# A change to a kernel

A Trainium2 kernel in Tile. Each change is traced through the code before it is run; then its result is given, and at the end why.

## The inputs

From the reference program:

~~~python
kernel_name = 'mk_cond_seq_d2_seqx_r4_11c476'
~~~

The reference program's inputs, by name, type and shape:

~~~text
x: float32 [64, 64, 256]
cond_1024: float32 [64, 256]
mask_BxSxSx11_ik0: int32 [64, 64, 64, 11]
L0_cond_W_self: float32 [256, 512]
L0_cond_b_self: float32 [256]
L0_cond_w_bias: float32 [11]
L0_cond_b_bias: float32 []
L0_cond_Wq: float32 [2, 256, 256]
L0_cond_bq: float32 [2, 256]
L0_cond_Wk: float32 [2, 256, 256]
L0_cond_bk: float32 [2, 256]
L0_cond_Wout: float32 [2, 16, 16, 256]
L0_cond_bout: float32 [2, 256]
L1_cond_Wqkv: float32 [256, 768]
L1_cond_bqkv: float32 [768]
L1_cond_Wproj: float32 [256, 256]
L1_cond_bproj: float32 [256]
L1_cond_W1: float32 [256, 1024]
L1_cond_b1: float32 [1024]
L1_cond_W2: float32 [1024, 256]
L1_cond_b2: float32 [256]
L1_cond_Wt: float32 [256, 1536]
L1_cond_bt: float32 [1536]
L1_cond_g1: float32 [256]
L1_cond_be1: float32 [256]
L1_cond_g2: float32 [256]
L1_cond_be2: float32 [256]
~~~

## The kernel

This version passes the check below.

~~~python
from contextlib import ExitStack
import concourse.bass as bass
import concourse.tile as tile
from concourse import mybir
from concourse.bass import ds, ts
from concourse.masks import make_identity
from concourse._compat import with_exitstack
F32 = mybir.dt.float32
I32 = mybir.dt.int32
AF = mybir.ActivationFunctionType
ALU = mybir.AluOpType
AX = mybir.AxisListType
PSUM = bass.MemoryType.PSUM
DRAM = bass.MemoryType.DRAM
P = 128
B, N, D = 64, 64, 256
H, HD = 16, 16
M = 20
L = 11
MLP = 1024
GB = 8
GT = GB * N
NG = B // GB
NT = GT // P
NEG = -9000000000000000.0
EPS = 1e-5
SCALE = 0.25
_COLS = [
    ("b_self", 2), ("bq0", 2), ("bq1", 2), ("bk0", 2), ("bk1", 2),
    ("bq", 2), ("bk", 2), ("bv", 2), ("bproj", 2), ("b1", 8), ("b2", 2), ("bt", 12),
    ("g1", 2), ("be1", 2), ("g2", 2), ("be2", 2),
]
COL = {}
NCOL = 0
for _n, _c in _COLS:
    COL[_n] = NCOL
    NCOL += _c
@with_exitstack
def graph_attention_then_dit_block(
    ctx: ExitStack,
    tc: tile.TileContext,
    x: bass.AP,
    x_t: bass.AP,
    cond: bass.AP,
    adj: bass.AP,
    adj_t: bass.AP,
    vecs: bass.AP,
    w_self: bass.AP,
    w_bias: bass.AP,
    b_bias: bass.AP,
    wq: bass.AP,
    wk: bass.AP,
    wout: bass.AP,
    bout: bass.AP,
    wqkv: bass.AP,
    wproj: bass.AP,
    w1: bass.AP,
    w2: bass.AP,
    wt: bass.AP,
    out: bass.AP,
):
    nc = tc.nc
    ctx.enter_context(tc.manual_schedule())
    const = ctx.enter_context(tc.tile_pool(name="const", bufs=1))
    wpool = ctx.enter_context(tc.tile_pool(name="weights", bufs=1))
    gp = ctx.enter_context(tc.tile_pool(name="group", bufs=1))
    two = ctx.enter_context(tc.tile_pool(name="two", bufs=2))
    small = ctx.enter_context(tc.tile_pool(name="small", bufs=2))
    dram = ctx.enter_context(tc.tile_pool(name="scratch", bufs=2, space=DRAM))
    ps = ctx.enter_context(tc.tile_pool(name="ps", bufs=1, space=PSUM))
    def unit(name):
        return gp.tile([P, 512], F32, tag="u", name=name, bufs=8)
    turn = [0]
    ring = [4]
    def bank(name):
        turn[0] = (turn[0] + 1) % ring[0]
        return ps.tile([P, 512], F32, tag=f"s{turn[0]}", name=name)
    def pair(which, name):
        return ps.tile([P, 2, 512], F32, tag=which, name=name)
    class Group:
        pass
    groups = [Group() for _ in range(NG)]
    def load_x(g):
        G = groups[g]
        G.x = two.tile([P, NT, D], F32, tag="x_g", name="x_g")
        nc.sync.dma_start(G.x, x[ts(g, GT), :].rearrange("(j p) f -> p j f", p=P))
    def load_xT(g):
        G = groups[g]
        G.xT = gp.tile([P, 2, GT], F32, tag="xT", name="xT")
        nc.sync.dma_start(G.xT, x_t[:, ts(g, GT)].rearrange("(c p) t -> p c t", p=P))
    def load_adj(g):
        G = groups[g]
        G.adj = []
        for src in (adj[ts(g, GT), 0 : M * L], adj_t[ts(g, GT), :]):
            a_d = two.tile([P, NT, M * L], I32, tag="a_d", name="a_d")
            nc.sync.dma_start(a_d, src.rearrange("(j p) c -> p j c", p=P))
            G.adj.append(a_d)
    def load_w(name, src, k, n, eng):
        t = wpool.tile([P, k, n], F32, tag=name, name=name)
        eng.dma_start(t, src.rearrange("(k p) n -> p k n", p=P))
        return t
    w_self_sb = load_w("w_self", w_self[0:D], 2, D, nc.scalar)
    load_xT(0)
    vec = const.tile([P, NCOL], F32, name="vec")
    nc.scalar.dma_start(vec, vecs)
    cond_sb = unit("cond_sb")
    nc.sync.dma_start(cond_sb[0:B, 0:D], cond)
    load_x(0)
    w_self_q = unit("w_self_q").rearrange("p (k n) -> p k n", k=2)
    nc.scalar.dma_start(w_self_q, w_self[D : 2 * D].rearrange("(k p) n -> p k n", p=P))
    load_adj(0)
    wb = const.tile([P, L], F32, name="wb")
    nc.gpsimd.dma_start(wb, w_bias.partition_broadcast(P))
    bb = const.tile([P, 1], F32, name="bb")
    nc.gpsimd.dma_start(bb, b_bias.partition_broadcast(P))
    bout_sb = const.tile([4 * M, 2 * D], F32, name="bout_sb")
    nc.gpsimd.dma_start(bout_sb, bout.partition_broadcast(4 * M))
    wk_sb = [load_w(f"wk{d}", wk[d], 2, D, nc.scalar) for d in range(2)]
    wout_sb = load_w("wout", wout, 2, 2 * D, nc.scalar)
    wq_sb = [load_w(f"wq{d}", wq[d], 2, D, nc.scalar) for d in range(2)]
    def col(name, c):
        return vec[:, COL[name] + c : COL[name] + c + 1]
    ident = const.tile([P, P], F32, name="ident")
    make_identity(nc, ident)
    hmask = const.tile([P, 8], F32, name="hmask")
    nc.gpsimd.memset(hmask, SCALE)
    nc.gpsimd.affine_select(
        out=hmask, in_=hmask, pattern=[[-HD, 8]], compare_op=ALU.is_ge, fill=0.0, base=0, channel_multiplier=1
    )
    nc.gpsimd.affine_select(
        out=hmask, in_=hmask, pattern=[[HD, 8]], compare_op=ALU.is_ge, fill=0.0, base=HD - 1, channel_multiplier=-1
    )
    hmask4 = const.tile([P, 4], F32, name="hmask4")
    nc.gpsimd.tensor_tensor(hmask4, hmask[:, 0:4], hmask[:, 4:8], ALU.add)
    mhalf = const.tile([P, 2], F32, name="mhalf")
    nc.gpsimd.memset(mhalf, -0.5)
    vblk = const.tile([6 * M, GB, 3, 6 * HD], F32, name="vblk")
    nc.gpsimd.memset(vblk, 0.0)
    v1 = [const.tile([P, 2, 2, 8, 2, HD], F32, name=f"v1_{i}") for i in range(2)]
    for t in v1:
        nc.gpsimd.memset(t, 0.0)
    siluT = const.tile([P, 2, B], F32, name="siluT")
    qwT = const.tile([P, 2, B], F32, name="qwT")
    gate = const.tile([P, 4, B], F32, name="gate")
    amp1 = const.tile([P, 2, B], F32, name="amp1")
    off1 = const.tile([P, 2, B], F32, name="off1")
    amp2 = const.tile([P, 2, B], F32, name="amp2")
    off2 = const.tile([P, 2, B], F32, name="off2")
    def conditioning_of_self():
        pc = bank("pc")
        for c in range(2):
            nc.tensor.transpose(pc[:, ts(c, B)], cond_sb[0:B, ts(c, P)], ident[0:B, 0:B])
        condT = unit("condT")[:, 0 : 2 * B].rearrange("p (c b) -> p c b", c=2)
        nc.vector.tensor_copy(condT, pc[:, 0 : 2 * B].rearrange("p (c b) -> p c b", c=2))
        nc.scalar.activation(siluT, condT, AF.Silu)
        pq = bank("pqw")
        for c in range(2):
            for k in range(2):
                nc.tensor.matmul(
                    pq[:, ts(c, B)], w_self_q[:, k, ts(c, P)], condT[:, k, :], start=(k == 0), stop=(k == 1)
                )
        nc.vector.tensor_copy(qwT, pq[:, 0 : 2 * B].rearrange("p (c b) -> p c b", c=2))
    tp_of = {}
    def time_projection(t):
        wt_sb = unit("wt_sb").rearrange("p (k n) -> p k n", k=2)
        nc.sync.dma_start(wt_sb, wt[:, ts(t, 2 * P)].rearrange("(k p) n -> p k n", p=P))
        pt = bank("pt")
        for c in range(2):
            for k in range(2):
                nc.tensor.matmul(pt[:, ts(c, B)], wt_sb[:, k, ts(c, P)], siluT[:, k, :], start=(k == 0), stop=(k == 1))
        if t % 3 == 2:
            dst = gate[:, ts(t // 3, 2), :]
        else:
            dst = unit("tp")[:, 0 : 2 * B].rearrange("p (c b) -> p c b", c=2)
        c0 = COL["bt"] + 2 * t
        nc.vector.tensor_tensor(
            dst, pt[:, 0 : 2 * B].rearrange("p (c b) -> p c b", c=2),
            vec[:, c0 : c0 + 2].unsqueeze(2).to_broadcast([P, 2, B]), ALU.add,
        )
        tp_of[t] = dst
        if t % 3 == 1:
            amp, off, g_, be_ = ((amp1, off1, "g1", "be1"), (amp2, off2, "g2", "be2"))[t // 3]
            shift, scale = tp_of[t - 1], tp_of[t]
            for c in range(2):
                nc.vector.tensor_scalar(amp[:, c, :], scale[:, c, :], 1.0, col(g_, c), ALU.add, ALU.mult)
                nc.vector.tensor_scalar(off[:, c, :], scale[:, c, :], 1.0, col(be_, c), ALU.add, ALU.mult)
                nc.vector.tensor_tensor(off[:, c, :], off[:, c, :], shift[:, c, :], ALU.add)
    def nonzero_rows(g):
        G = groups[g]
        rs = small.tile([P, NT], F32, tag="rs", name="rs", bufs=1)
        nc.vector.tensor_reduce(rs, G.x, AX.X, ALU.add)
        G.nzb = gp.tile([P, GT], F32, tag="nzb", name="nzb")
        if g == 0:
            nzw = unit("nzw").rearrange("p (j n) -> p j n", j=NT)
            nc.vector.tensor_scalar(nzw, rs.unsqueeze(2).to_broadcast([P, NT, P]), 0.0, None, ALU.not_equal)
            pz = bank("pz")
            for j in range(NT):
                nc.tensor.matmul(pz[:, ts(j, P)], nzw[:, j, :], ident, start=True, stop=True)
            nc.scalar.copy(G.nzb, pz)
            return
        nz = small.tile([P, NT], F32, tag="nz", name="nz", bufs=1)
        nc.vector.tensor_scalar(nz, rs, 0.0, None, ALU.not_equal)
        nzd = dram.tile([GT], F32, tag="nzd", name="nzd")
        nc.sync.dma_start(nzd.rearrange("(j p) -> p j", p=P), nz)
        nc.sync.dma_start(G.nzb, nzd.partition_broadcast(P))
    def self_features(g, c):
        G = groups[g]
        if c == 0:
            G.sfT = two.tile([P, 2, GT], F32, tag="sfT", name="sfT")
            G.kv = gp.tile([P, 2, GB * M], F32, tag="kv", name="kv")
        tq = gp.tile([P, GT], F32, tag="tq", name="tq")
        nc.gpsimd.tensor_tensor(
            tq.rearrange("p (b n) -> p b n", n=N), G.nzb.rearrange("p (b n) -> p b n", n=N),
            qwT[:, c, ts(g, GB)].unsqueeze(2).to_broadcast([P, GB, N]), ALU.mult,
        )
        pf = bank("pf")
        for k in range(2):
            nc.tensor.matmul(pf, w_self_sb[:, k, ts(c, P)], G.xT[:, k, :], start=(k == 0), stop=(k == 1))
        nc.vector.scalar_tensor_tensor(G.sfT[:, c, :], pf, col("b_self", c), tq, ALU.add, ALU.add)
        nc.gpsimd.tensor_copy(
            G.kv[:, c, :].rearrange("p (b m) -> p b m", m=M),
            G.sfT[:, c, :].rearrange("p (b n) -> p b n", n=N)[:, :, 0:M],
        )
    def mask_step(g, i):
        G = groups[g]
        rows = NT * M
        d, what = divmod(i, 3)
        if i == 0:
            G.cnt = small.tile([P, 2 * rows], F32, tag="cnt", name="cnt", bufs=1)
            G.vb = small.tile([P, 2 * rows], F32, tag="vb", name="vb", bufs=1)
        a3 = G.adj[d].rearrange("p j (m l) -> p (j m) l", l=L) if d < 2 else None
        if d < 2 and what == 0:
            nc.vector.tensor_reduce(G.cnt[:, ts(d, rows)], a3, AX.X, ALU.add)
        elif d < 2 and what == 1:
            nc.vector.tensor_tensor(a3.bitcast(F32), a3, wb.unsqueeze(1).to_broadcast([P, rows, L]), ALU.mult)
        elif d < 2:
            nc.vector.tensor_reduce(G.vb[:, ts(d, rows)], a3.bitcast(F32), AX.X, ALU.add)
        else:
            G.keep = small.tile([P, 2, NT, M], F32, tag="keep", name="keep")
            keep_f = G.keep.rearrange("p d j m -> p (d j m)")
            nc.vector.tensor_scalar(keep_f, G.cnt, 0.0, None, ALU.is_gt)
            G.term = small.tile([P, 2, NT, M], F32, tag="term", name="term")
            term_f = G.term.rearrange("p d j m -> p (d j m)")
            nc.vector.tensor_scalar(term_f, keep_f, -1.0, -NEG, ALU.add, ALU.mult)
            nc.vector.scalar_tensor_tensor(term_f, G.vb, bb, term_f, ALU.add, ALU.add)
    def graph_v(g, h2):
        G = groups[g]
        if h2 == 0:
            G.vd = dram.tile([GB * M, 2 * D], F32, tag="vd", name="vd")
        pv = bank("pv")
        for k in range(2):
            nc.tensor.matmul(
                pv[0 : 4 * M, :], G.kv[:, k, ts(h2, 4 * M)], wout_sb[:, k, :], start=(k == 0), stop=(k == 1)
            )
        v_sb = small.tile([4 * M, 2 * D], F32, tag="v_sb", name="v_sb")
        nc.vector.tensor_tensor(v_sb, pv[0 : 4 * M, :], bout_sb, ALU.add)
        nc.sync.dma_start(G.vd[ts(h2, 4 * M), :], v_sb)
    def graph_v_spread(g):
        src = groups[g].vd.rearrange("(b m) (d f) -> d m b f", m=M, d=2)
        for r in range(3):
            n = (6 if r == 0 else 5) * HD
            first = 0 if r == 0 else (6 + 5 * (r - 1)) * HD
            for d in range(2):
                nc.sync.dma_start(vblk[ds((2 * r + d) * M, M), :, r, 0:n], src[d][:, :, ds(first, n)])
    def graph_k(g, d):
        G = groups[g]
        if d == 0:
            G.kT = gp.tile([P, NT, 2, 2, 2 * M], F32, tag="kT", name="kT")
        pk = bank("pk")
        for c in range(2):
            for k in range(2):
                nc.tensor.matmul(
                    pk[:, ts(c, GB * M)], wk_sb[d][:, k, ts(c, P)], G.kv[:, k, :], start=(k == 0), stop=(k == 1)
                )
        for c in range(2):
            nc.scalar.activation(
                G.kT[:, :, d, c, :], pk[:, ts(c, GB * M)].rearrange("p (j r) -> p j r", j=NT), AF.Identity,
                bias=col(f"bk{d}", c),
            )
    def graph_q(g, d, c):
        G = groups[g]
        if d == 0 and c == 0:
            G.qT = gp.tile([P, 2, 2, GT], F32, tag="qT", name="qT")
        pq = bank("pqT")
        for k in range(2):
            nc.tensor.matmul(pq, wq_sb[d][:, k, ts(c, P)], G.sfT[:, k, :], start=(k == 0), stop=(k == 1))
        nc.scalar.activation(G.qT[:, d, c, :], pq, AF.Identity, bias=col(f"bq{d}", c))
    class Tile:
        pass
    def graph_keys(g, j):
        G = groups[g]
        G.kblk = getattr(G, "kblk", {})
        kblk = G.kblk[j] = two.tile([P, 2, 2, 2, 4 * M], F32, tag="kblk", name="kblk")
        nc.gpsimd.tensor_tensor(
            kblk.rearrange("p d c s (h m) -> p (d c s) h m", h=4),
            G.kT[:, j].rearrange("p d c (s m) -> p (d c s) m", s=2).unsqueeze(2).to_broadcast([P, 8, 4, M]),
            hmask4.unsqueeze(1).unsqueeze(3).to_broadcast([P, 8, 4, M]), ALU.mult,
        )
    def graph_scores(g, j, which):
        G = groups[g]
        t = Tile()
        t.g, t.j = g, j
        t.pa = pair(which, "pa")
        kblk = G.kblk[j]
        for d in range(2):
            for c in range(2):
                for r in range(2):
                    for s in range(2):
                        nc.tensor.matmul(
                            t.pa[ts(s, N), r, ds((2 * d + c) * 4 * M, 4 * M)],
                            G.qT[ts(r, 64), d, c, ds(j * P + s * N, N)],
                            kblk[ts(r, 64), d, c, s, :], start=True, stop=True,
                        )
        return t
    def graph_masked(t):
        G, j = groups[t.g], t.j
        t.w = two.tile([P, H, 2, M], F32, tag="w", name="w")
        for d in range(2):
            nc.vector.tensor_tensor(
                t.w[:, :, d, :].rearrange("p (r h) m -> p r h m", r=2),
                t.pa[:, :, ts(d, 8 * M)].rearrange("p r (h m) -> p r h m", h=8),
                G.keep[:, d, j, :].unsqueeze(1).unsqueeze(1).to_broadcast([P, 2, 8, M]), ALU.mult,
            )
        nc.gpsimd.tensor_tensor(t.w, t.w, G.term[:, :, j, :].unsqueeze(1).to_broadcast([P, H, 2, M]), ALU.add)
    def graph_exp(t):
        wf = t.w.rearrange("p h d m -> p (h d) m")
        mx = small.tile([P, 2 * H], F32, tag="mx", name="mx")
        nc.vector.tensor_reduce(mx, wf, AX.X, ALU.max)
        nc.vector.tensor_tensor(wf, wf, mx.unsqueeze(2).to_broadcast([P, 2 * H, M]), ALU.subtract)
        nc.scalar.activation(wf, wf, AF.Exp)
    def graph_normal(t):
        wf = t.w.rearrange("p h d m -> p (h d) m")
        sm = small.tile([P, 2 * H], F32, tag="sm", name="sm")
        nc.vector.tensor_reduce(sm, wf, AX.X, ALU.add)
        nc.vector.reciprocal(sm, sm)
        nc.gpsimd.tensor_tensor(wf, wf, sm.unsqueeze(2).to_broadcast([P, 2 * H, M]), ALU.mult)
    def graph_turned(t):
        wT = t.wT = gp.tile([6 * M, 6, P], F32, tag="wT", name="wT")
        pa, pb = bank("pwa"), bank("pwb")
        for i in range(6):
            nh = 3 if i < 5 else 1
            nc.tensor.transpose(
                (pa if i < 4 else pb)[0 : 2 * nh * M, ts(i % 4, P)],
                t.w[:, ds(3 * i, nh)].rearrange("p h d m -> p (h d m)"), ident,
            )
        nc.scalar.copy(wT[:, 0:4, :], pa[0 : 6 * M, :].rearrange("p (i t) -> p i t", i=4))
        nc.scalar.copy(wT[:, 4, :], pb[0 : 6 * M, 0:P])
        nc.scalar.copy(wT[0 : 2 * M, 5, :], pb[0 : 2 * M, ts(1, P)])
    def graph_output(t, po):
        G, j, wT = groups[t.g], t.j, t.wT
        for c in range(2):
            nc.tensor.matmul(
                po[:, ts(c, P)], G.sfT[:, c, ts(j, P)], ident, start=(c == 0), stop=False, skip_group_check=True
            )
        for i in range(6):
            nh = 3 if i < 5 else 1
            for s in range(2):
                nc.tensor.matmul(
                    po[ts(s, N), ds(i * 3 * HD, nh * HD)], wT[0 : 2 * nh * M, i, ts(s, N)],
                    vblk[0 : 2 * nh * M, 2 * j + s, 0:nh, ts(i, HD)],
                    start=False, stop=(i == 5), skip_group_check=True,
                )
        if j == 0:
            G.x1 = two.tile([P, NT, D], F32, tag="x1", name="x1")
        nc.vector.scalar_tensor_tensor(G.x1[:, j, :], po[:, 0:D], 0.0, G.x[:, j, :], ALU.max, ALU.add)
    def norm_stats(key, xs, j):
        if j % 2 == 0:
            key.mv = getattr(key, "mv", {})
            key.mv[j // 2] = small.tile([P, 2, 2], F32, tag="mv", name="mv", bufs=3)
        st = small.tile([P, 6], F32, tag="st", name="st")
        nc.vector.bn_stats(st, xs[:, j, :])
        nc.vector.bn_aggr(key.mv[j // 2][:, j % 2, :], st)
    def norm_rstd(key, j2):
        key.rstd = small.tile([P, 2], F32, tag="rstd", name="rstd")
        nc.vector.tensor_scalar(key.rstd, key.mv[j2][:, :, 1], EPS, None, ALU.add)
        nc.gpsimd.tensor_tensor(key.rstd, key.rstd, mhalf, ALU.pow)
    def normed(key, xs, j2):
        key.xn = two.tile([P, 2, D], F32, tag="xn", name="xn")
        for i in range(2):
            nc.vector.tensor_scalar(
                key.xn[:, i, :], xs[:, 2 * j2 + i, :], key.mv[j2][:, i, 0:1], key.rstd[:, i : i + 1],
                ALU.subtract, ALU.mult,
            )
    def modulated(key, hT, j2, amp, off, g):
        pt = bank("phT")
        for c in range(2):
            for i in range(2):
                nc.tensor.transpose(pt[:, ds((2 * c + i) * P, P)], key.xn[:, i, ts(c, P)], ident)
        h4 = hT[:, :, ts(j2, 2 * P)].rearrange("p c (b n) -> p c b n", n=N)
        b4 = ds(g * GB + 4 * j2, 4)
        nc.vector.tensor_tensor(
            h4, pt.rearrange("p (c b n) -> p c b n", c=2, n=N),
            amp[:, :, b4].unsqueeze(3).to_broadcast([P, 2, 4, N]), ALU.mult,
        )
        nc.gpsimd.tensor_tensor(h4, h4, off[:, :, b4].unsqueeze(3).to_broadcast([P, 2, 4, N]), ALU.add)
    def new_hT(name):
        return gp.tile([P, 2, GT], F32, tag=name, name=name)
    def block_qk(g, i, c):
        G = groups[g]
        if i == 1 and c == 0:
            G.qk = gp.tile([P, 2, 2, GT], F32, tag="qk", name="qk")
        pp = bank("pqk")
        for k in range(2):
            nc.tensor.matmul(pp, wqkv_sb[:, k, ds(i * D + c * P, P)], G.hT[:, k, :], start=(k == 0), stop=(k == 1))
        nc.scalar.activation(G.qk[:, i, c, :], pp, AF.Identity, bias=col("bk" if i else "bq", c))
    def block_v(g, j2):
        pv = bank("pv1")
        for t in range(2):
            for k in range(2):
                nc.tensor.matmul(
                    pv[:, ts(t, D)], groups[g].hT[:, k, ts(2 * j2 + t, P)], wqkv_sb[:, k, 2 * D : 3 * D],
                    start=(k == 0), stop=(k == 1),
                )
        pv5 = pv.rearrange("p (t i r e) -> p t i r e", t=2, i=8, r=2)
        for r in range(2):
            for s in range(2):
                nc.scalar.copy(v1[j2][ts(r, N), s, :, :, r, :], pv5[ts(s, N), :, :, r, :])
    def block_keys(g, j):
        G = groups[g]
        G.kb = getattr(G, "kb", {})
        kb = G.kb[j] = two.tile([P, 2, 2, 4 * N], F32, tag="kb", name="kb")
        for c in range(2):
            nc.gpsimd.tensor_tensor(
                kb[:, c].rearrange("p s (h m) -> p s h m", h=4),
                G.qk[:, 1, c, ts(j, P)].rearrange("p (s m) -> p s m", s=2).unsqueeze(2).to_broadcast([P, 2, 4, N]),
                hmask4.unsqueeze(1).unsqueeze(3).to_broadcast([P, 2, 4, N]), ALU.mult,
            )
    def block_scores(g, j):
        G = groups[g]
        t = Tile()
        t.g, t.j = g, j
        t.pa = pair("pe", "psc")
        for c in range(2):
            for r in range(2):
                for s in range(2):
                    nc.tensor.matmul(
                        t.pa[ts(s, N), r, ts(c, 4 * N)], G.qk[ts(r, 64), 0, c, ds(j * P + s * N, N)],
                        G.kb[j][ts(r, 64), c, s, :], start=True, stop=True,
                    )
        return t
    def block_exp(t):
        pa3 = t.pa.rearrange("p r (h m) -> p (r h) m", m=N)
        mx = small.tile([P, H], F32, tag="mx1", name="mx1")
        nc.vector.tensor_reduce(mx, pa3, AX.X, ALU.max)
        t.pr = two.tile([P, H, N], F32, tag="pr", name="pr")
        nc.vector.tensor_tensor(t.pr, pa3, mx.unsqueeze(2).to_broadcast([P, H, N]), ALU.subtract)
        nc.scalar.activation(t.pr, t.pr, AF.Exp)
    def block_normal(t):
        sm = small.tile([P, H], F32, tag="sm1", name="sm1")
        nc.vector.tensor_reduce(sm, t.pr, AX.X, ALU.add)
        nc.vector.reciprocal(sm, sm)
        nc.gpsimd.tensor_tensor(t.pr, t.pr, sm.unsqueeze(2).to_broadcast([P, H, N]), ALU.mult)
    def block_turned(t):
        t.pT = gp.tile([P, 8, P], F32, tag="pT", name="pT")
        for q4 in range(2):
            pt = bank("ppT")
            for i in range(4):
                nc.tensor.transpose(
                    pt[:, ts(i, P)], t.pr[:, ts(q4 * 4 + i, 2), :].rearrange("p h m -> p (h m)"), ident
                )
            nc.scalar.copy(t.pT[:, ts(q4, 4), :], pt.rearrange("p (i t) -> p i t", i=4))
    def block_attended(t, pa):
        G, j = groups[t.g], t.j
        for c in range(2):
            for s in range(2):
                for i in range(4):
                    nc.tensor.matmul(
                        pa[ts(i, 32), ds(c * P + s * N, N)],
                        v1[j // 2][:, s, j % 2, 4 * c + i].rearrange("p r e -> p (r e)"),
                        t.pT[:, 4 * c + i, ts(s, N)], start=True, stop=True,
                        tile_position=(0, 32 * i),
                    )
        if j == 0:
            G.aoT = gp.tile([P, 2, GT], F32, tag="aoT", name="aoT")
        nc.vector.tensor_tensor(
            G.aoT[:, :, ts(j, P)], pa[:, 0 : 2 * P].rearrange("p (c t) -> p c t", c=2),
            vec[:, COL["bv"] : COL["bv"] + 2].unsqueeze(2).to_broadcast([P, 2, P]), ALU.add,
        )
    def gated(dst, py, bname, which, g, c):
        nc.vector.scalar_tensor_tensor(
            dst.rearrange("p (b n) -> p b n", n=N), py.rearrange("p (b n) -> p b n", n=N),
            col(bname, c), gate[:, 2 * which + c, ts(g, GB)].unsqueeze(2).to_broadcast([P, GB, N]),
            ALU.add, ALU.mult,
        )
    def block_proj(g, c):
        G = groups[g]
        py = bank("pproj")
        for k in range(2):
            nc.tensor.matmul(py, wproj_sb[:, k, ts(c, P)], G.aoT[:, k, :], start=(k == 0), stop=(k == 1))
        if c == 0:
            G.yT = []
        G.yT.append(unit("yT"))
        gated(G.yT[c], py, "bproj", 0, g, c)
    def residual(yT, dst, res, j2):
        pt = bank("pyT")
        for jj in range(2):
            for c in range(2):
                nc.tensor.transpose(pt[:, ds(jj * D + c * P, P)], yT[c][:, ts(2 * j2 + jj, P)], ident)
        nc.vector.tensor_tensor(
            dst[:, ts(j2, 2), :], pt.rearrange("p (j f) -> p j f", j=2), res[:, ts(j2, 2), :], ALU.add
        )
    def mlp_up(g, m):
        G = groups[g]
        if m == 0:
            G.u = []
        pu = bank("pu")
        for k in range(2):
            nc.tensor.matmul(pu, w1_sb[:, k, ts(m, P)], G.h2T[:, k, :], start=(k == 0), stop=(k == 1))
        G.u.append(unit("u"))
        nc.scalar.activation(G.u[m], pu, AF.Gelu, bias=col("b1", m))
    def mlp_down(g, c, *ms):
        G = groups[g]
        for m in ms:
            if m == 0:
                G.py = ps.tile([P, 512], F32, tag="s3", name="py")
            nc.tensor.matmul(G.py, w2_sb[:, m, ts(c, P)], G.u[m], start=(m == 0), stop=(m == 7))
    def mlp_gated(g, c):
        G = groups[g]
        if c == 0:
            y = gp.tile([P, 2, GT], F32, tag="h2T", name="y2T")
            G.y2T = [y[:, i, :] for i in range(2)]
        gated(G.y2T[c], G.py, "b2", 1, g, c)
    def mlp_out(g, j2):
        G = groups[g]
        residual(G.y2T, G.x2, G.x2, j2)
        if j2 == 1:
            nc.sync.dma_start(out[ts(g, GT), :].rearrange("(j p) f -> p j f", p=P), G.x2)
    def slot(g, j, before, fill):
        ring[0] = 3
        turn[0] %= 3
        e_on, c_on = 0 <= g < NG, g + 1 < NG
        Eb, Cb = before
        E = block_scores(g, j) if e_on else None
        C = graph_scores(g + 1, j, "pc") if c_on else None
        fill("f0")
        if j + 1 < NT:
            if e_on:
                block_keys(g, j + 1)
            if c_on:
                graph_keys(g + 1, j + 1)
        if E:
            block_exp(E)
        if C:
            graph_masked(C)
        if Eb:
            block_turned(Eb)
        if Cb:
            graph_turned(Cb)
        fill("d0")
        if E:
            block_normal(E)
        fill("f1")
        if C:
            graph_exp(C)
        if Eb:
            block_attended(Eb, pair("pe", "pao")[:, 0])
        if Cb:
            graph_output(Cb, pair("pc", "po")[:, 0])
            norm_stats(groups[g + 1], groups[g + 1].x1, j - 1)
        fill("f2")
        if C:
            graph_normal(C)
        fill("d1")
        fill("f3")
        return E, C
    def boundary(g, before):
        Eb, Cb = before
        ring[0] = 4 if g < NG else 3
        turn[0] %= 3
        e_on, c_on, a_on, m_on = 0 <= g < NG, g + 1 < NG, g + 2 < NG, g - 2 >= 0
        G = groups[g] if e_on else None
        if c_on:
            graph_k(g + 1, 0)
            graph_k(g + 1, 1)
        if m_on and g < NG:
            mlp_gated(g - 2, 1)
        if c_on:
            graph_v(g + 1, 1)
            graph_keys(g + 1, 0)
        if m_on and g < NG:
            mlp_out(g - 2, 0)
            mlp_out(g - 2, 1)
        if Eb:
            block_turned(Eb)
        if Cb:
            graph_turned(Cb)
        if g == NG:
            mlp_down(g - 2, 1, *range(4))
        if c_on:
            graph_q(g + 1, 0, 0)
        if Eb:
            block_attended(Eb, pair("pe", "pao")[:, 0])
        if Cb:
            graph_output(Cb, pair("pc", "po")[:, 0])
            norm_stats(G, G.x1, 3)
            norm_rstd(G, 1)
        if c_on:
            graph_v_spread(g + 1)
            graph_q(g + 1, 0, 1)
        if a_on:
            load_x(g + 2)
            load_xT(g + 2)
            load_adj(g + 2)
        if Eb:
            block_proj(g - 1, 0)
        if Cb:
            normed(G, G.x1, 1)
        if Eb:
            block_proj(g - 1, 1)
        if Cb:
            modulated(G, G.hT, 1, amp1, off1, g)
        if c_on:
            graph_q(g + 1, 1, 0)
        K = [Tile(), Tile()]
        if Eb:
            A = groups[g - 1]
            A.x2 = two.tile([P, NT, D], F32, tag="x2", name="x2")
            for j2 in range(2):
                residual(A.yT, A.x2, A.x1, j2)
                for i in range(2):
                    norm_stats(K[j2], A.x2, 2 * j2 + i)
                norm_rstd(K[j2], j2)
        if g == NG:
            mlp_down(g - 2, 1, 4, 5)
        if e_on:
            block_qk(g, 1, 0)
            block_qk(g, 1, 1)
            block_keys(g, 0)
        if Eb:
            for j2 in range(2):
                normed(K[j2], A.x2, j2)
        if e_on:
            block_qk(g, 0, 0)
        if Eb:
            A.h2T = new_hT("h2T") if g < NG else gp.tile([P, 2, GT], F32, tag="hT", name="h2T")
            modulated(K[0], A.h2T, 0, amp2, off2, g - 1)
        if g == NG:
            mlp_down(g - 2, 1, 6, 7)
        if e_on:
            block_qk(g, 0, 1)
        if Eb:
            modulated(K[1], A.h2T, 1, amp2, off2, g - 1)
        if c_on:
            graph_q(g + 1, 1, 1)
        if a_on and g >= 0:
            nonzero_rows(g + 2)
    def half_normed(g, step):
        G = groups[g]
        if step == 0:
            norm_rstd(G, 0)
        elif step == 1:
            normed(G, G.x1, 0)
        else:
            G.hT = new_hT("hT")
            modulated(G, G.hT, 0, amp1, off1, g)
    def period(g):
        m, n, a = g - 1, g + 1, g + 2
        def up(*ms):
            return [(mlp_up, m, i) for i in ms] if m >= 0 else []
        def down(c, *ms):
            return [(mlp_down, m, c) + ms] if m >= 0 and (g < NG - 1 or c == 0) else []
        def masks(*steps):
            return [(mask_step, a, i) for i in steps] if a < NG else []
        def ahead(f, *args):
            return [(f, a) + args] if a < NG else []
        def next_(f, *args):
            return [(f, n) + args] if n < NG else []
        fills = [
            {
                "d0": masks(0),
                "f1": [(block_v, g, 0)],
                "f2": [(block_v, g, 1)],
                "d1": masks(1),
                "f3": up(0, 1, 2, 3),
            },
            {
                "f0": down(0, 0, 1),
                "d0": masks(2),
                "f1": ahead(self_features, 0),
                "f2": ahead(self_features, 1),
                "d1": masks(3),
                "f3": up(4, 5),
            },
            {
                "f0": down(0, 2, 3),
                "d0": masks(4),
                "f1": down(0, 4, 5),
                "f2": ahead(graph_v, 0),
                "d1": masks(5) + next_(half_normed, 0),
                "f3": up(6, 7),
            },
            {
                "f0": down(0, 6, 7),
                "d0": masks(6) + next_(half_normed, 1) + ([(mlp_gated, m, 0)] if m >= 0 else []),
                "f1": down(1, 0, 1, 2),
                "f2": next_(half_normed, 2),
                "f3": down(1, 3, 4, 5, 6, 7),
            },
        ]
        before = None, None
        for j in range(NT):
            def fill(where):
                for f, *args in fills[j].get(where, []):
                    f(*args)
            before = slot(g, j, before, fill)
        return before
    def first_period():
        graph_keys(0, 1)
        c = [graph_scores(0, 0, "pc"), graph_scores(0, 1, "pe")]
        for i in range(2):
            graph_masked(c[i])
        time_projection(0)
        time_projection(1)
        graph_keys(0, 2)
        for i in range(2):
            graph_exp(c[i])
        nonzero_rows(1)
        for i in range(2):
            graph_normal(c[i])
        graph_keys(0, 3)
        time_projection(2)
        c += [graph_scores(0, 2, "pc"), graph_scores(0, 3, "pe")]
        for i in range(2):
            graph_turned(c[i])
            graph_masked(c[2 + i])
            if i == 0:
                self_features(1, 0)
            graph_output(c[i], bank("po"))
            norm_stats(groups[0], groups[0].x1, i)
            graph_exp(c[2 + i])
            mask_step(1, i)
        half_normed(0, 0)
        self_features(1, 1)
        for i in range(2):
            graph_normal(c[2 + i])
            mask_step(1, 2 + i)
        half_normed(0, 1)
        graph_v(1, 0)
        half_normed(0, 2)
        graph_turned(c[2])
        time_projection(3)
        graph_output(c[2], bank("po"))
        norm_stats(groups[0], groups[0].x1, 2)
        time_projection(4)
        time_projection(5)
        for i in range(4, 7):
            mask_step(1, i)
        return None, c[3]
    conditioning_of_self()
    nonzero_rows(0)
    self_features(0, 0)
    self_features(0, 1)
    for i in range(7):
        mask_step(0, i)
    graph_v(0, 0)
    boundary(-1, (None, None))
    wqkv_sb = load_w("wqkv", wqkv, 2, 3 * D, nc.scalar)
    wproj_sb = load_w("wproj", wproj, 2, D, nc.scalar)
    w1_sb = load_w("w1", w1, 2, MLP, nc.scalar)
    w2_sb = load_w("w2", w2, 8, D, nc.scalar)
    before = first_period()
    for g in range(NG):
        boundary(g, before)
        before = period(g)
    boundary(NG, before)
    last = NG - 1
    mlp_gated(last - 1, 1)
    ring[0] = 3
    turn[0] = 0
    for i in range(9):
        if i < 8:
            mlp_up(last, i)
        if i == 1:
            mlp_out(last - 1, 0)
            mlp_out(last - 1, 1)
        if i > 0:
            mlp_down(last, 0, i - 1)
    mlp_gated(last, 0)
    mlp_down(last, 1, *range(8))
    mlp_gated(last, 1)
    ring[0] = 4
    mlp_out(last, 0)
    mlp_out(last, 1)
def kernel(**inputs):
    import numpy as np
    import concourse.bacc as bacc
    from concourse.bass_utils import run_bass_kernel_spmd
    a = {k: np.asarray(v) for k, v in inputs.items()}
    l0 = {k[len("L0_cond_"):]: v for k, v in a.items() if k.startswith("L0_cond_")}
    l1 = {k[len("L1_cond_"):]: v for k, v in a.items() if k.startswith("L1_cond_")}
    adj = a["mask_BxSxSx11_ik0"]
    order = np.arange(D).reshape(2, 2, 4, HD).transpose(1, 0, 2, 3).reshape(-1)
    in_order = np.concatenate([order, D + order, 2 * D + np.arange(D)])
    l1["bqkv"], l1["Wqkv"] = l1["bqkv"][in_order], l1["Wqkv"][:, in_order]
    for name in ("Wq", "bq", "Wk", "bk"):
        l0[name] = l0[name][:, order]
    v_order = np.concatenate([np.arange(r, H, 3) for r in range(3)])
    for name in ("Wout", "bout"):
        v = l0[name]
        l0[name] = v.reshape((2, H, HD) + v.shape[3 if name == "Wout" else 2 :])[:, v_order]
    vectors = [
        l0["b_self"], l0["bq"][0], l0["bq"][1], l0["bk"][0], l0["bk"][1],
        l1["bqkv"], l1["bproj"], l1["b1"], l1["b2"], l1["bt"],
        l1["g1"], l1["be1"], l1["g2"], l1["be2"],
    ]
    arrays = {
        "x": a["x"].reshape(B * N, D),
        "x_t": a["x"].reshape(B * N, D).T,
        "cond": a["cond_1024"],
        "adj": adj.reshape(B * N, N * L),
        "adj_t": adj[:, :M].transpose(0, 2, 1, 3).reshape(B * N, M * L),
        "vecs": np.concatenate([v.reshape(-1, P) for v in vectors]).T,
        "w_self": l0["W_self"].T,
        "w_bias": l0["w_bias"],
        "b_bias": l0["b_bias"].reshape(1),
        "wq": l0["Wq"].transpose(0, 2, 1),
        "wk": l0["Wk"].transpose(0, 2, 1),
        "wout": l0["Wout"].transpose(3, 0, 1, 2).reshape(D, 2 * D),
        "bout": l0["bout"].reshape(2 * D),
        "wqkv": l1["Wqkv"],
        "wproj": l1["Wproj"],
        "w1": l1["W1"],
        "w2": l1["W2"],
        "wt": l1["Wt"],
    }
    nc = bacc.Bacc("TRN2", target_bir_lowering=False, num_devices=1)
    sent, args = {}, []
    for name, v in arrays.items():
        v = np.ascontiguousarray(v)
        sent[f"in_{name}"] = v
        args.append(nc.dram_tensor(f"in_{name}", v.shape, mybir.dt.from_np(v.dtype), kind="ExternalInput").ap())
    args.append(nc.dram_tensor("out_0", (B * N, D), F32, kind="ExternalOutput").ap())
    with tile.TileContext(nc) as tc:
        graph_attention_then_dit_block(tc, *args)
    r = run_bass_kernel_spmd(nc, [sent], core_ids=[0])
    return r.results[0]["out_0"].reshape(B, N, D)
~~~

## The check

Each version is built for the chip and then run in the instruction-level simulator with its race detector on. The run must end, and the outputs must be finite and agree with the reference within bounds. A version can fail by a data race, a semaphore race, a deadlock, NaN or inf, wrong values, a read of memory that it has not written, or a refusal by the build. The simulator fills memory that was never written with NaN and refuses most reads of bytes that still belong to an earlier tile. Tile gives a tile its slot at its first write; tiles of one tag take their slots in the order in which the code first writes them, while other ready work may be reordered; a deadlock over slots is found when the kernel is built. The race detector takes semaphore waits and drains, with what follows from them, as order. Queue order serves between TensorE's matmuls and transposes, except in the row-tile case below; on another engine it does not order a compute instruction's write after an earlier compute instruction's read, whatever the distance. It also counts as data races, when nothing orders them, two engines on one PSUM bank and 32-partition quadrant, reads included; two matmuls from different row tiles of one tiling mode into one bank and quadrant; and two Pool instructions in which different Q7 cores both read or both write the same 16 partitions, the cores being counted from each operand's start partition. A wait on an engine's compute instruction covers its earlier compute instructions. Most reads of SBUF or PSUM bytes last written under another tensor's name are refused, padding included.

## Change 1, to the kernel above

~~~diff
--- before.py
+++ after.py
@@ -109,6 +109,7 @@
     w_self_q = unit("w_self_q").rearrange("p (k n) -> p k n", k=2)
     nc.scalar.dma_start(w_self_q, w_self[D : 2 * D].rearrange("(k p) n -> p k n", p=P))
     load_adj(0)
+    load_x(1)
     wb = const.tile([P, L], F32, name="wb")
     nc.gpsimd.dma_start(wb, w_bias.partition_broadcast(P))
     bb = const.tile([P, 1], F32, name="bb")
@@ -118,6 +119,12 @@
     wk_sb = [load_w(f"wk{d}", wk[d], 2, D, nc.scalar) for d in range(2)]
     wout_sb = load_w("wout", wout, 2, 2 * D, nc.scalar)
     wq_sb = [load_w(f"wq{d}", wq[d], 2, D, nc.scalar) for d in range(2)]
+    wt_sb = []
+    def load_wt(t):
+        wt_sb.append(unit("wt_sb").rearrange("p (k n) -> p k n", k=2))
+        nc.scalar.dma_start(wt_sb[t], wt[:, ts(t, 2 * P)].rearrange("(k p) n -> p k n", p=P))
+    for t in range(4):
+        load_wt(t)
     def col(name, c):
         return vec[:, COL[name] + c : COL[name] + c + 1]
     ident = const.tile([P, P], F32, name="ident")
@@ -162,16 +169,14 @@
         nc.vector.tensor_copy(qwT, pq[:, 0 : 2 * B].rearrange("p (c b) -> p c b", c=2))
     tp_of = {}
     def time_projection(t):
-        wt_sb = unit("wt_sb").rearrange("p (k n) -> p k n", k=2)
-        nc.sync.dma_start(wt_sb, wt[:, ts(t, 2 * P)].rearrange("(k p) n -> p k n", p=P))
         pt = bank("pt")
         for c in range(2):
             for k in range(2):
-                nc.tensor.matmul(pt[:, ts(c, B)], wt_sb[:, k, ts(c, P)], siluT[:, k, :], start=(k == 0), stop=(k == 1))
+                nc.tensor.matmul(pt[:, ts(c, B)], wt_sb[t][:, k, ts(c, P)], siluT[:, k, :], start=(k == 0), stop=(k == 1))
         if t % 3 == 2:
             dst = gate[:, ts(t // 3, 2), :]
         else:
-            dst = unit("tp")[:, 0 : 2 * B].rearrange("p (c b) -> p c b", c=2)
+            dst = small.tile([P, 2, B], F32, tag="tp", name="tp")
         c0 = COL["bt"] + 2 * t
         nc.vector.tensor_tensor(
             dst, pt[:, 0 : 2 * B].rearrange("p (c b) -> p c b", c=2),
@@ -181,16 +186,18 @@
         if t % 3 == 1:
             amp, off, g_, be_ = ((amp1, off1, "g1", "be1"), (amp2, off2, "g2", "be2"))[t // 3]
             shift, scale = tp_of[t - 1], tp_of[t]
-            for c in range(2):
-                nc.vector.tensor_scalar(amp[:, c, :], scale[:, c, :], 1.0, col(g_, c), ALU.add, ALU.mult)
-                nc.vector.tensor_scalar(off[:, c, :], scale[:, c, :], 1.0, col(be_, c), ALU.add, ALU.mult)
-                nc.vector.tensor_tensor(off[:, c, :], off[:, c, :], shift[:, c, :], ALU.add)
+            g2, be2 = (
+                vec[:, COL[n_] : COL[n_] + 2].unsqueeze(2).to_broadcast([P, 2, B]) for n_ in (g_, be_)
+            )
+            nc.vector.scalar_tensor_tensor(amp, scale, 1.0, g2, ALU.add, ALU.mult)
+            nc.vector.scalar_tensor_tensor(off, scale, 1.0, be2, ALU.add, ALU.mult)
+            nc.vector.tensor_tensor(off, off, shift, ALU.add)
     def nonzero_rows(g):
         G = groups[g]
         rs = small.tile([P, NT], F32, tag="rs", name="rs", bufs=1)
         nc.vector.tensor_reduce(rs, G.x, AX.X, ALU.add)
         G.nzb = gp.tile([P, GT], F32, tag="nzb", name="nzb")
-        if g == 0:
+        if g < 2:
             nzw = unit("nzw").rearrange("p (j n) -> p j n", j=NT)
             nc.vector.tensor_scalar(nzw, rs.unsqueeze(2).to_broadcast([P, NT, P]), 0.0, None, ALU.not_equal)
             pz = bank("pz")
@@ -203,20 +210,27 @@
         nzd = dram.tile([GT], F32, tag="nzd", name="nzd")
         nc.sync.dma_start(nzd.rearrange("(j p) -> p j", p=P), nz)
         nc.sync.dma_start(G.nzb, nzd.partition_broadcast(P))
+    def self_cond(g, c):
+        G = groups[g]
+        G.tq = getattr(G, "tq", {})
+        G.tq[c] = two.tile([P, GT], F32, tag="tq", name="tq")
+        nc.gpsimd.tensor_tensor(
+            G.tq[c].rearrange("p (b n) -> p b n", n=N), G.nzb.rearrange("p (b n) -> p b n", n=N),
+            qwT[:, c, ts(g, GB)].unsqueeze(2).to_broadcast([P, GB, N]), ALU.mult,
+        )
+    def self_product(g, c):
+        G = groups[g]
+        if c == 0:
+            G.pf = {}
+        pf = G.pf[c] = bank("pf")
+        for k in range(2):
+            nc.tensor.matmul(pf, w_self_sb[:, k, ts(c, P)], G.xT[:, k, :], start=(k == 0), stop=(k == 1))
     def self_features(g, c):
         G = groups[g]
         if c == 0:
             G.sfT = two.tile([P, 2, GT], F32, tag="sfT", name="sfT")
             G.kv = gp.tile([P, 2, GB * M], F32, tag="kv", name="kv")
-        tq = gp.tile([P, GT], F32, tag="tq", name="tq")
-        nc.gpsimd.tensor_tensor(
-            tq.rearrange("p (b n) -> p b n", n=N), G.nzb.rearrange("p (b n) -> p b n", n=N),
-            qwT[:, c, ts(g, GB)].unsqueeze(2).to_broadcast([P, GB, N]), ALU.mult,
-        )
-        pf = bank("pf")
-        for k in range(2):
-            nc.tensor.matmul(pf, w_self_sb[:, k, ts(c, P)], G.xT[:, k, :], start=(k == 0), stop=(k == 1))
-        nc.vector.scalar_tensor_tensor(G.sfT[:, c, :], pf, col("b_self", c), tq, ALU.add, ALU.add)
+        nc.vector.scalar_tensor_tensor(G.sfT[:, c, :], G.pf[c], col("b_self", c), G.tq[c], ALU.add, ALU.add)
         nc.gpsimd.tensor_copy(
             G.kv[:, c, :].rearrange("p (b m) -> p b m", m=M),
             G.sfT[:, c, :].rearrange("p (b n) -> p b n", n=N)[:, :, 0:M],
@@ -472,10 +486,8 @@
                     )
         if j == 0:
             G.aoT = gp.tile([P, 2, GT], F32, tag="aoT", name="aoT")
-        nc.vector.tensor_tensor(
-            G.aoT[:, :, ts(j, P)], pa[:, 0 : 2 * P].rearrange("p (c t) -> p c t", c=2),
-            vec[:, COL["bv"] : COL["bv"] + 2].unsqueeze(2).to_broadcast([P, 2, P]), ALU.add,
-        )
+        for c in range(2):
+            nc.scalar.activation(G.aoT[:, c, ts(j, P)], pa[:, ts(c, P)], AF.Identity, bias=col("bv", c))
     def gated(dst, py, bname, which, g, c):
         nc.vector.scalar_tensor_tensor(
             dst.rearrange("p (b n) -> p b n", n=N), py.rearrange("p (b n) -> p b n", n=N),
@@ -530,6 +542,7 @@
         turn[0] %= 3
         e_on, c_on = 0 <= g < NG, g + 1 < NG
         Eb, Cb = before
+        fill("p")
         E = block_scores(g, j) if e_on else None
         C = graph_scores(g + 1, j, "pc") if c_on else None
         fill("f0")
@@ -544,23 +557,24 @@
             graph_masked(C)
         if Eb:
             block_turned(Eb)
+        fill("f1")
         if Cb:
             graph_turned(Cb)
-        fill("d0")
         if E:
             block_normal(E)
-        fill("f1")
+        fill("d0")
         if C:
             graph_exp(C)
         if Eb:
             block_attended(Eb, pair("pe", "pao")[:, 0])
+        fill("f2")
         if Cb:
             graph_output(Cb, pair("pc", "po")[:, 0])
             norm_stats(groups[g + 1], groups[g + 1].x1, j - 1)
-        fill("f2")
+        fill("d1")
         if C:
             graph_normal(C)
-        fill("d1")
+        fill("d2")
         fill("f3")
         return E, C
     def boundary(g, before):
@@ -569,13 +583,14 @@
         turn[0] %= 3
         e_on, c_on, a_on, m_on = 0 <= g < NG, g + 1 < NG, g + 2 < NG, g - 2 >= 0
         G = groups[g] if e_on else None
-        if c_on:
+        if c_on and g > 0:
             graph_k(g + 1, 0)
             graph_k(g + 1, 1)
         if m_on and g < NG:
             mlp_gated(g - 2, 1)
+        if c_on and g > 0:
+            graph_v(g + 1, 1)
         if c_on:
-            graph_v(g + 1, 1)
             graph_keys(g + 1, 0)
         if m_on and g < NG:
             mlp_out(g - 2, 0)
@@ -586,7 +601,7 @@
             graph_turned(Cb)
         if g == NG:
             mlp_down(g - 2, 1, *range(4))
-        if c_on:
+        if c_on and g > 0:
             graph_q(g + 1, 0, 0)
         if Eb:
             block_attended(Eb, pair("pe", "pao")[:, 0])
@@ -596,7 +611,8 @@
             norm_rstd(G, 1)
         if c_on:
             graph_v_spread(g + 1)
-            graph_q(g + 1, 0, 1)
+            if g > 0:
+                graph_q(g + 1, 0, 1)
         if a_on:
             load_x(g + 2)
             load_xT(g + 2)
@@ -609,8 +625,11 @@
             block_proj(g - 1, 1)
         if Cb:
             modulated(G, G.hT, 1, amp1, off1, g)
-        if c_on:
+        if c_on and g > 0:
             graph_q(g + 1, 1, 0)
+        if g == 0:
+            mask_step(1, 3)
+            mask_step(1, 4)
         K = [Tile(), Tile()]
         if Eb:
             A = groups[g - 1]
@@ -642,8 +661,11 @@
             modulated(K[1], A.h2T, 1, amp2, off2, g - 1)
         if c_on:
             graph_q(g + 1, 1, 1)
-        if a_on and g >= 0:
+        if a_on:
             nonzero_rows(g + 2)
+        if g == 0:
+            mask_step(1, 5)
+            mask_step(1, 6)
     def half_normed(g, step):
         G = groups[g]
         if step == 0:
@@ -667,33 +689,34 @@
             return [(f, n) + args] if n < NG else []
         fills = [
             {
+                "f1": [(block_v, g, 0), (block_v, g, 1)],
                 "d0": masks(0),
-                "f1": [(block_v, g, 0)],
-                "f2": [(block_v, g, 1)],
-                "d1": masks(1),
-                "f3": up(0, 1, 2, 3),
+                "d2": masks(1) + ahead(self_cond, 0) + ahead(self_cond, 1),
+                "f3": up(0, 1, 2, 3) if g > 0 else [(time_projection, t) for t in (3, 4, 5)],
             },
             {
                 "f0": down(0, 0, 1),
-                "d0": masks(2),
-                "f1": ahead(self_features, 0),
-                "f2": ahead(self_features, 1),
-                "d1": masks(3),
+                "f1": ahead(self_product, 0),
+                "d0": ahead(self_features, 0),
+                "f2": ahead(self_product, 1),
+                "d1": ahead(self_features, 1),
+                "d2": masks(2, 3),
                 "f3": up(4, 5),
             },
             {
                 "f0": down(0, 2, 3),
+                "f1": down(0, 4, 5),
                 "d0": masks(4),
-                "f1": down(0, 4, 5),
                 "f2": ahead(graph_v, 0),
-                "d1": masks(5) + next_(half_normed, 0),
+                "d2": masks(5) + next_(half_normed, 0),
                 "f3": up(6, 7),
             },
             {
+                "p": next_(half_normed, 1),
                 "f0": down(0, 6, 7),
-                "d0": masks(6) + next_(half_normed, 1) + ([(mlp_gated, m, 0)] if m >= 0 else []),
-                "f1": down(1, 0, 1, 2),
-                "f2": next_(half_normed, 2),
+                "f1": next_(half_normed, 2) + ([(mlp_gated, m, 0)] if m >= 0 else []),
+                "f2": down(1, 0, 1, 2),
+                "d2": masks(6),
                 "f3": down(1, 3, 4, 5, 6, 7),
             },
         ]
@@ -705,55 +728,78 @@
             before = slot(g, j, before, fill)
         return before
     def first_period():
-        graph_keys(0, 1)
         c = [graph_scores(0, 0, "pc"), graph_scores(0, 1, "pe")]
         for i in range(2):
             graph_masked(c[i])
+        self_product(1, 0)
+        self_product(1, 1)
+        graph_keys(0, 2)
+        nonzero_rows(1)
+        for i in range(2):
+            graph_exp(c[i])
+            self_cond(1, i)
         time_projection(0)
         time_projection(1)
-        graph_keys(0, 2)
-        for i in range(2):
-            graph_exp(c[i])
-        nonzero_rows(1)
         for i in range(2):
             graph_normal(c[i])
+        for i in range(2):
+            self_features(1, i)
+        c.append(graph_scores(0, 2, "pc"))
         graph_keys(0, 3)
+        c.append(graph_scores(0, 3, "pe"))
+        mask_step(1, 0)
+        graph_turned(c[0])
+        graph_masked(c[2])
+        graph_k(1, 0)
+        graph_output(c[0], bank("po"))
+        norm_stats(groups[0], groups[0].x1, 0)
+        graph_turned(c[1])
+        graph_masked(c[3])
+        graph_k(1, 1)
+        graph_exp(c[2])
+        graph_output(c[1], bank("po"))
+        norm_stats(groups[0], groups[0].x1, 1)
+        half_normed(0, 0)
+        graph_q(1, 0, 0)
+        graph_exp(c[3])
+        graph_v(1, 0)
+        graph_normal(c[2])
+        graph_v(1, 1)
+        graph_normal(c[3])
+        half_normed(0, 1)
+        graph_q(1, 0, 1)
+        half_normed(0, 2)
         time_projection(2)
-        c += [graph_scores(0, 2, "pc"), graph_scores(0, 3, "pe")]
-        for i in range(2):
-            graph_turned(c[i])
-            graph_masked(c[2 + i])
-            if i == 0:
-                self_features(1, 0)
-            graph_output(c[i], bank("po"))
-            norm_stats(groups[0], groups[0].x1, i)
-            graph_exp(c[2 + i])
-            mask_step(1, i)
-        half_normed(0, 0)
-        self_features(1, 1)
-        for i in range(2):
-            graph_normal(c[2 + i])
-            mask_step(1, 2 + i)
-        half_normed(0, 1)
-        graph_v(1, 0)
-        half_normed(0, 2)
+        mask_step(1, 1)
         graph_turned(c[2])
-        time_projection(3)
+        graph_q(1, 1, 0)
         graph_output(c[2], bank("po"))
         norm_stats(groups[0], groups[0].x1, 2)
-        time_projection(4)
-        time_projection(5)
-        for i in range(4, 7):
-            mask_step(1, i)
+        mask_step(1, 2)
         return None, c[3]
     conditioning_of_self()
+    for t in (4, 5):
+        load_wt(t)
+    self_product(0, 0)
+    self_product(0, 1)
+    load_xT(1)
     nonzero_rows(0)
-    self_features(0, 0)
-    self_features(0, 1)
+    for c in range(2):
+        self_cond(0, c)
+        self_features(0, c)
+    for d in range(2):
+        graph_k(0, d)
+    for h2 in range(2):
+        graph_v(0, h2)
+    graph_v_spread(0)
+    graph_keys(0, 0)
+    graph_keys(0, 1)
     for i in range(7):
         mask_step(0, i)
-    graph_v(0, 0)
-    boundary(-1, (None, None))
+    load_adj(1)
+    for d in range(2):
+        for c in range(2):
+            graph_q(0, d, c)
     wqkv_sb = load_w("wqkv", wqkv, 2, 3 * D, nc.scalar)
     wproj_sb = load_w("wproj", wproj, 2, D, nc.scalar)
     w1_sb = load_w("w1", w1, 2, MLP, nc.scalar)
~~~

### Trace

1. The diff, hunk by hunk.
- `load_x(1)` moves up (tag `x_g`, 2 slots). `load_wt` puts four `wt_sb` tiles on tag `u` (8 slots), with two more after `conditioning_of_self()`.
- `time_projection` reads `wt_sb[t]`. `tp` moves to `small` (2 slots). The modulation vectors use three wide DVE instructions.
- `nonzero_rows` takes the matmul path for `g < 2`.
- `self_features` splits into `self_cond` (tag `tq`, 2 slots), `self_product` (PSUM `pf`) and the DVE sum.
- `block_attended` evacuates on ScalarE.
- `slot` gains fills `p` and `d2` and moves others. `boundary` skips some work at `g == 0` and adds `mask_step(1, 3..6)`.
- `period`, `first_period` and the prologue are reordered. `boundary(-1, ...)` disappears.

2. Does SBUF still fit? Bytes per partition, small tiles padded to 32:
- const 24448.
- weights 38912.
- group without `tq`: 62208.
- `two` with two `tq`: 70528 + 4096 = 74624.
- small with two `tp` of 512: 8992 + 1024 = 10016.
- The sum is 210208. The Trainium skill puts the usable space at about 208 KiB, so about 2,600 bytes remain.

3. Tag `u` in the prologue: `cond_sb`, `w_self_q`, wt0 to wt3, `condT` make seven; wt4 is the eighth. wt5 takes a slot freed by `cond_sb` or `w_self_q`, both last read in `conditioning_of_self`. At `nzw` of group 1 the six weight tiles are live. The slots of `condT` and the first `nzw` are free by then, and slots come from a free pool, so the tag has room.

4. New operands. `scalar_tensor_tensor(amp, scale, 1.0, g2, ALU.add, ALU.mult)` gives (scale+1)*g2 on [P,2,B], all in SBUF, with `g2` a broadcast of `vec`. The old value is unchanged. `tp` 0 and 1 are read before `tp` 3 and 4 are written. The ScalarE evacuation reads `pa[:, ts(c, P)]` in PSUM with a [P,1] bias from `vec`, a legal form that adds the same bias per column block.

5. Is each moved input still produced in time?
- `load_xT(1)` follows both `self_product(0, c)`, the only readers of `xT(0)`.
- `kT(1)` is first written after `graph_keys(0, 3)`.
- `qT(1)` follows all four `graph_scores(0, j)`.
- `kv(1)` follows `graph_k(0)` and `graph_v(0)`.
- `graph_q(1,0,0)`, `(1,0,1)`, `(1,1,0)` are in `first_period`, and `graph_q(1,1,1)` stays in `boundary(0)`.
- `graph_v_spread(1)` comes after `graph_output` of tile 3.
- `amp2`, `off2` and the second half of `gate` are written in `period(0)` slot 0 and first read in `boundary(1)` or later.

6. Tag `a_d` has two slots. In `boundary(0)`, `load_adj(2)` stands before `mask_step(1, 3)`, which still reads `adj[1]` of group 1. Does that lock? The first `a_d` takes the slot freed by `mask_step(1, 2)`. The second waits on the sync queue until `mask_step(1, 5)` on DVE. Before that step DVE needs `load_x(2)`, which is earlier on the sync queue, and the DMAs of `nonzero_rows(2)` are not needed by the masks. Taken queue by queue there is no cycle, though a builder placing instructions strictly in whole-program order would stop here.

7. PSUM rings: `bank` gives `s{turn}` with `bufs=1`, and `ring[0]` is 4 in the prologue. The calls are:
- pc s1, pqw s2.
- `pf` of group 0: s3, s0.
- pz s1.
- `graph_k` s2, s3.
- `graph_v` s0, s1.
- `graph_q` s2, s3, s0, s1.

When `graph_k(0, 1)` wants s3, `self_features(0, 0)` has already read it. `graph_v(0, 0)` wants s0 after `self_features(0, 1)`. The prologue holds.

8. `first_period`, continuing from turn 1. `self_product(1, 0)` takes s2, `self_product(1, 1)` s3, `pz` in `nonzero_rows(1)` s0, `time_projection(0)` s1, `time_projection(1)` s2 again. Has `pf` of (1, 0) been read by then? Its reader is `nc.vector.scalar_tensor_tensor(G.sfT[:, c, :], G.pf[c], ...)` inside `self_features(1, 0)`. That call sits after `time_projection(1)` and after both `graph_normal` calls. So the fifth `bank` call wants a bank whose tile has an unread accessor further down the code.

9. Following the wait. The matmuls of `time_projection(1)` on TensorE wait for the release of s2. The release needs the DVE instruction of `self_features(1, 0)`. On the DVE queue, ahead of that instruction, stands the `nc.vector.tensor_tensor` of `time_projection(1)`, which reads the `pt` those matmuls write, followed by the amp and off instructions. The Trainium skill calls the VectorE queue strict FIFO. In code order, DVE waits on TensorE and TensorE on a later DVE instruction: a cycle.

10. Could reordering break it? If the scheduler moved `self_features(1, 0)` ahead on DVE, the cycle would vanish, since its inputs `pf` and `tq` depend on nothing in `time_projection(1)`. Against this stands `ctx.enter_context(tc.manual_schedule())`, whose body is not printed. Its name, and the hand-interleaved order of the kernel, point to engines following the code. This remains the chief uncertainty.

11. The same question in `period`, ring 3. Slot 1 takes `self_product(a, 0)` as one bank, then `graph_turned` takes two, then `self_features(a, 0)` reads before a fourth call. `self_product(a, 1)` at `f2` is read at `d1`; `graph_output` uses a pair. That fits. In slot 3, `mlp_gated(m, 0)` follows the last `mlp_down` of column 0 and precedes `G.py`'s next write in s3, so that tag is in order too.

12. Slot 3 normalisation: `norm_stats` for rows 0 and 1 of group g+1 run in slots 1 and 2. `half_normed` 0 follows at slot 2 `d2`, step 1 at `p`, step 2 at `f1`. `hT(1)` is written after `block_v(0)` and `block_qk(0)`, the readers of `hT(0)`.

13. Weighing. No wrong value, uninitialised read or illegal operand appeared. The heaviest finding is bank s2 in `first_period`: five bank requests while the first tile is still unread, with its reader behind the fifth request's consumer on DVE. If code order is kept, the build should meet a slot cycle before anything runs; the early `load_adj(2)` is a second, weaker hazard of the same kind. The forecast is a deadlock, with a pass possible if the scheduler may lift `self_features(1, 0)` forward.

Verdict before the run: it deadlocks (chance of passing: 30 in 100).

### Result

The version deadlocked.

~~~text
DeadlockException: Deadlock detected!
Tile pt_350 (needed by I-351, InstMatmult from kernel.py::175) is waiting for a slot of tag 's2' of pool 'ps' (bufs=1); all of that tag's slots are held by pf_312.
If the tiles on a line above must be live at the same time, raise bufs= for their tag or give some of them another tag.
  line 879, in kernel: with tile.TileContext(nc) as tc:
~~~

## Trying a fix

Steps 8 and 9 found this fault: `pt_350` is the `pt` of `time_projection(1)`, the fifth `bank` call of `first_period`, and `pf_312` is the tile of `self_product(1, 0)` on `s2`, whose only reader, in `self_features(1, 0)`, stands behind it.

~~~diff
--- before.py
+++ after.py
@@ -739,10 +739,10 @@
             graph_exp(c[i])
             self_cond(1, i)
-        time_projection(0)
-        time_projection(1)
         for i in range(2):
             graph_normal(c[i])
         for i in range(2):
             self_features(1, i)
+        time_projection(0)
+        time_projection(1)
         c.append(graph_scores(0, 2, "pc"))
         graph_keys(0, 3)
~~~

Both `pf` tiles are read before `s2` is asked for again, and `amp1` and `off1` are still written before `half_normed(0, 2)`. The order of `bank` calls and the space total stay as they were. The later calls recount without a cycle. What remains is the second `a_d` of `load_adj(2)`, which waits for `mask_step(1, 5)`; queue by queue that wait resolves. A fault hidden in the reordered `slot` or `boundary` is the main risk. Chance of passing: 84 in 100.

The patched version passed the check.

The pass confirms that with `self_features(1, i)` ahead of both projections the build finds no slot cycle, and that the forecast's wait of the second `a_d` resolves; the patched version was not run on a chip. The patch cures the fault. It gives up the place of `time_projection(0)` and `time_projection(1)` ahead of `graph_normal`. Moving both `self_product(1, c)` calls down to just before `self_features` would be another place to mend; that was not run.

## Why change 1 failed

The rule that decides the case is that a slot is reused only after its tile's last use. Pool `ps` has `bufs=1`, so tag `s2` has one slot, and the message names `pf_312` as its holder. That `manual_schedule` makes every engine keep code order is inferred, since its body is not printed; here the message and the patch show that the read of `pf_312` was not moved ahead of `time_projection(1)`. Before the change, `self_features` wrote and read `pf` within one call, so no other `bank` request came between.

On a chip. The build stops while the instructions are being ordered, so no program exists and nothing reaches a chip.

The trace in hindsight. Steps 8 and 9 decided the case, and both hold.

Step 10 rested on the unprinted body of `manual_schedule`; the result shows that `self_features(1, 0)` was not lifted ahead. The second hazard, step 6's `load_adj(2)` before `mask_step(1, 3)`, is still in the patched version, so it does not stop the build. The space sum of step 2, 210208 bytes, recounts the same, and the patched version, with the same tiles, was built.

To carry over. When a change splits a PSUM tile's write from its read, count the `bank` calls between them against the ring. If the count comes round to the same tag, check that the read does not wait, through its engine's order or through data from another engine, for work that needs the new tile.
